# A change to a kernel

A Trainium2 kernel in raw Bass. Each change is traced through the code before it is run; then its result is given, and at the end why.

## The inputs

From the reference program:

~~~python
kernel_name = 'mk_seq_postln_d1_jaxref_r8_343fdb'
_drawn_inputs = setup_inputs
def setup_inputs(seed: int=0):
    np.random.seed(seed)
    _w = jnp.asarray
    def _L0_attn_setup():
        import jax, jax.numpy as jnp
        import numpy as np
        NUM_HEADS = 16
        HIDDEN = 128
        HEAD_DIM = HIDDEN // NUM_HEADS
        B, L = (2, 256)
        key = jax.random.key(seed)
        ks = jax.random.split(key, 5)
        scale = 1.0 / np.sqrt(HIDDEN)
        return {'x': jax.random.normal(ks[0], (B, L, HIDDEN), dtype=jnp.float32), 'Wq': jax.random.normal(ks[1], (HIDDEN, HIDDEN), dtype=jnp.float32) * scale, 'Wk': jax.random.normal(ks[2], (HIDDEN, HIDDEN), dtype=jnp.float32) * scale, 'Wv': jax.random.normal(ks[3], (HIDDEN, HIDDEN), dtype=jnp.float32) * scale, 'Wo': jax.random.normal(ks[4], (HIDDEN, HIDDEN), dtype=jnp.float32) * scale}
    _L0_attn_in = _L0_attn_setup()
    def _L0_ffn_setup():
        import jax, jax.numpy as jnp
        import numpy as np
        B, L, D = (2, 128, 128)
        HID, E, K = (256, 8, 2)
        key = jax.random.key(seed)
        ks = jax.random.split(key, 4)
        std = 0.02
        return {'x': jax.random.normal(ks[0], (B, L, D), dtype=jnp.float32), 'router_scale': jnp.ones((D,), dtype=jnp.float32), 'router_w': jax.random.normal(ks[1], (D, E), dtype=jnp.float32) * std, 'gating_w': jax.random.normal(ks[2], (E, 2, HID, D), dtype=jnp.float32) * std, 'linear_w': jax.random.normal(ks[3], (E, HID, D), dtype=jnp.float32) * std, 'per_expert_scale': jnp.ones((E,), dtype=jnp.float32)}
    _L0_ffn_in = _L0_ffn_setup()
    _d = {'L0_attn_x': _L0_attn_in['x'], 'L0_attn_Wq': _L0_attn_in['Wq'], 'L0_attn_Wk': _L0_attn_in['Wk'], 'L0_attn_Wv': _L0_attn_in['Wv'], 'L0_attn_Wo': _L0_attn_in['Wo'], 'L0_ffn_router_scale': _L0_ffn_in['router_scale'], 'L0_ffn_router_w': _L0_ffn_in['router_w'], 'L0_ffn_gating_w': _L0_ffn_in['gating_w'], 'L0_ffn_linear_w': _L0_ffn_in['linear_w'], 'L0_ffn_per_expert_scale': _L0_ffn_in['per_expert_scale']}
    _x0 = _d['L0_attn_x']
    _d['L0_attn_x'] = jax.random.normal(jax.random.fold_in(jax.random.key(seed), 1), (1, 2048, 128), dtype=_x0.dtype)
    del _x0
    return _d
def setup_inputs(seed=0):
    import zlib
    import numpy as np
    out = dict(_drawn_inputs(seed))
    spreads = {'L0_ffn_router_scale': (1.0, 0.6), 'L0_ffn_per_expert_scale': (1.0, 0.6)}
    factors = {'L0_attn_Wq': 3.459,
     'L0_ffn_router_w': 8.0,
     'L0_ffn_gating_w': 8.0,
     'L0_ffn_linear_w': 8.0}
    for name, (base, spread) in spreads.items():
        noise = np.random.default_rng([zlib.crc32(name.encode()), seed]).standard_normal(out[name].shape)
        drawn = base * np.exp(spread * noise) if base else spread * noise
        out[name] = jnp.asarray(drawn.astype(out[name].dtype))
    for name, factor in factors.items():
        out[name] = (out[name] * factor).astype(out[name].dtype)
    return out
~~~

## The kernel

This version passes the check below. Parts that the changes do not touch are left out, as marked.

~~~python
from contextlib import ExitStack
import concourse.bass as bass
from concourse import mybir
from concourse.alu_op_type import AluOpType as ALU
F32 = mybir.dt.float32
F32R = mybir.dt.float32r
I32 = mybir.dt.int32
U32 = mybir.dt.uint32
ACT = mybir.ActivationFunctionType
AX = mybir.AxisListType
P = 128
D = 128
T = 2048
CHUNKS = T // P
GROUP = 4
GROUPS = CHUNKS // GROUP
PAIR = 2
PAIRS = CHUNKS // PAIR
H, HD = 16, 8
HE = HD + 1
KV = H * HE * HD
HEADS = [(0, 6), (6, 12), (12, 16)]
E, K, HID = 8, 2, 256
HB = HID // P
REGION = T + P
SPARE = E * REGION
BUFS = 8
FULL = T * K // P
TILES = FULL + E - 1
ROUNDS, REST = divmod(TILES, BUFS)
NSPARE = TILES - FULL
PADS = E + NSPARE
ROW = D + 2
LN_EPS, RMS_EPS, DEN_MIN = 1e-5, 1e-6, 1e-6
BELOW = -3.0e38
CONST = {}
# ... lines 37 to 41 left out
NCONST = _at
class Steps:
    def __init__(self, eng, sem):
        self.eng, self.sem, self.base, self.n = eng, sem, 0, 0
    def start(self, base):
        self.base, self.n = base, 0
    def ready(self, last=0):
        self.eng.wait_ge(self.sem, self.base + self.n - last)
    def did(self, ins):
        ins.then_inc(self.sem, 1)
        self.n += 1
    def chain(self, ins):
        self.did(ins)
        self.ready()
def build(nc, xT, x, wqkv, wo, rw, rscale, pes, gate_w, lin_w, consts, out):
    zbuf = nc.dram_tensor("zbuf", (SPARE + NSPARE * P, ROW), F32, kind="Internal").ap()
    both = nc.dram_tensor("both", (K * T + PADS * P, D), F32, kind="Internal").ap()
    with ExitStack() as ctx:
        def sb(name, shape, dt=F32):
            return ctx.enter_context(nc.sbuf_tensor(name, shape, dt))
        def bank(name, shape):
            return ctx.enter_context(nc.psum_tensor(name, shape, F32))
        def sem(name):
            return ctx.enter_context(nc.semaphore(name))
        C = sb("C", [P, NCONST])
        def const(name):
            a, b = CONST[name]
            return C[:, a:b]
# ... lines 70 to 73 left out
        w_r = sb("w_r", [P, E])
# ... lines 75 to 95 left out
        pads = sb("pads", [P, PADS, ROW])
        zero = sb("zero", [P, H * HE])
        y = sb("y", [P, GROUP + 1, D])
        zs = sb("zs", [P, GROUP, D])
        junk = sb("junk", [P, 2, D])
        rows = sb("rows", [P, GROUP, K, ROW])
        zT = sb("zT", [P, GROUP, P])
        lgs = sb("lgs", [P, GROUP, E])
        ysum = sb("ysum", [P, GROUP])
        negm = sb("negm", [P, GROUP])
        ssq = sb("ssq", [P, GROUP])
        vare = sb("vare", [P, GROUP])
        rstd = sb("rstd", [P, GROUP])
# ... lines 109 to 114 left out
        R = {n: sb("r_" + n, [P, GROUP, E]) for n in names}
# ... lines 116 to 119 left out
        comb12 = sb("comb12", [P, K, GROUP, E])
        tok = sb("tok", [P, K * GROUP])
        rank = sb("rank", [P, 2, GROUP, E])
        base = sb("base", [P, GROUP + 1, E])
        pos12 = sb("pos12", [P, K, GROUP, E])
        slot_f = sb("slot_f", [P, K * GROUP])
        slot = sb("slot", [P, K * GROUP], I32)
        cnt_i = sb("cnt_i", [P, E], I32)
        nt_f = sb("nt_f", [P, E])
        nt_i = sb("nt_i", [P, E], I32)
        nt_s = sb("nt_s", [P, E], I32)
        ntile = sb("ntile", [P, E])
        cumA = sb("cumA", [P, E])
        cumB = sb("cumB", [P, E])
# ... lines 134 to 159 left out
        B = [bank(f"bank{i}", [P, 512]) for i in range(8)]
        qkv_ps = B[0]
        pre_ps = B[2:5]
        state_ps = B[5][:, 0:H * HE]
        turn_ps = B[1]
        qT_ps, oT_ps = B[1][:, 0:P], B[1][:, P:2 * P]
        inter_ps, rank_ps = B[6][:, 0:H * HE], B[6][:, 256:256 + 2 * GROUP * E]
        y_ps, lg_ps = B[7][:, 0:D], B[7][:, 256:256 + GROUP * E]
# ... lines 168 to 179 left out
        act_in = sem("act_in")
# ... lines 181 to 203 left out
        z_done = sem("z_done")
        zsq_done = sem("zsq_done")
        v_z_done = sem("v_z_done")
        v_zsq_done = sem("v_zsq_done")
        zTp_done = sem("zTp_done")
        zT_done = sem("zT_done")
        lg_done = sem("lg_done")
# ... lines 211 to 219 left out
        rows_done = sem("rows_done")
        route_done = sem("route_done")
        scattered = sem("scattered")
# ... lines 223 to 249 left out
        res_done = sem("res_done")
        res2_done = sem("res2_done")
        stored = sem("stored")
        pads_done = sem("pads_done")
        scatter_go = sem("scatter_go")
        dve_steps = sem("dve_steps")
        def exists(g, m):
            return not isinstance(g, int) or 0 <= GROUP * g + m < CHUNKS
        def groups(eng, step, start=lambda g: None):
            for m in range(-2, 2):
                step(0, m, None)
            for m in range(2, 6):
                step(0, m, None)
            with eng.Fori(1, GROUPS - 1) as g:
                start(g)
                for m in range(2, 6):
                    step(g, m, m - 2)
            start(GROUPS - 1)
            for m in range(2, 6):
                step(GROUPS - 1, m, m - 2)
        def at(k):
            return slice(k, k + 1) if isinstance(k, int) else bass.ds(k, 1)
        def after(eng, signal, count):
            if not (isinstance(count, int) and count <= 0):
                eng.wait_ge(signal, count)
        def tiles(eng, *stages):
            def step(k, n, rounds=0):
                for lag, stage in stages:
                    if not isinstance(k, int) or 0 <= k - lag < TILES:
                        stage(k - lag, (n - lag) % BUFS, rounds + (n - lag) // BUFS)
            for k in range(REST):
                step(k, k)
            with eng.Fori(0, ROUNDS) as i:
                for b in range(BUFS):
                    step(BUFS * i + (REST + b), REST + b, i)
            for k in range(TILES, TILES + max(lag for lag, _ in stages)):
                step(k, k)
        block = ctx.enter_context(nc.Block())
        @block.sync
        def _(sp):
# ... lines 290 to 293 left out
                    sp.dma_start(C[:, :], consts).then_inc(c_loaded, 16)
            sp.dma_start(w_o[:, :], wo).then_inc(wr_loaded, 16)
            sp.dma_start(w_rs[:, :], rscale).then_inc(z_saved, 16)
            sp.dma_start(pes_b[:, :], pes).then_inc(wr_loaded, 16)
            sp.dma_start(xs[:, :, :], x.rearrange("(c p) d -> p c d", p=P)).then_inc(x_loaded, 16)
            def save_z(g):
                if isinstance(g, int) and g == GROUPS - 1:
                    sp.wait_ge(z_done, GROUP * g + GROUP // 2)
                    sp.wait_ge(v_z_done, GROUP // 2)
                else:
                    sp.wait_ge(z_done, GROUP * g + GROUP)
                sp.dma_start(zall[:, bass.ds(GROUP * g, GROUP), :], zs[:, :, :]).then_inc(z_saved, 16)
            def load(g):
                for j in range(GROUP):
                    n = GROUP * g + j
                    sp.wait_ge(qkv_done, n - GROUP + 1)
                    sp.dma_start(xTs[:, j, :], xT[:, bass.ds(n * P, P)]).then_inc(xT_loaded[j], 16)
                if not isinstance(g, int):
                    save_z(g - 2)
# ... lines 313 to 325 left out
            for e in range(E):
                sp.reg_load(end, cnt_i[0:1, e:e + 1])
                at = sp.snap(end, min_val=0, max_val=SPARE - P)
                sp.dma_start(zbuf[bass.ds(at, P), :], pads[:, e, :]).then_inc(padded, 16)
            sp.dma_start(zbuf[SPARE:, :].rearrange("(b p) r -> p b r", p=P), pads[:, E:, :]).then_inc(padded, 16)
            sp.wait_ge(table_done, 1)
            first_rows = []
# ... lines 333 to 336 left out
            sp.wait_ge(padded, 16 * (E + 1))
            sp.wait_ge(scattered, 16 * (K * CHUNKS + 1))
            for b in range(BUFS):
                sp.dma_start(zin[:, b, :], zbuf[bass.ds(first_rows[b], P), :]).then_inc(zin_loaded[b], 16)
# ... lines 341 to 347 left out
            for k in range(BUFS * ROUNDS, TILES):
# ... lines 349 to 351 left out
                sp.wait_ge(placed[b], 16 * ROUNDS)
                sp.dma_start(zin[:, b, :], zbuf[bass.ds(at_row, P), :]).then_inc(zin_loaded[b], 16)
            for b in range(BUFS):
                sp.wait_ge(placed[b], 16 * (ROUNDS + (b < REST)))
# ... lines 356 to 367 left out
        def _(pool):
            pool.dma_start(w_r0[:, :], rw).then_inc(scattered, 16)
            pool.memset(v1[:, :, :], 1.0).then_inc(pool_set_up, 1)
            pool.memset(pads[:, :, :], 0.0).then_inc(pool_set_up, 1)
            pool.wait_ge(c_loaded, 16)
            pool.wait_ge(pool_set_up, 2)
            pool.tensor_copy(pads[:, :, D + 1].bitcast(I32), const("pad"))\
                .then_inc(pads_done, 1)
            def outer(g, m):
                n, s = GROUP * g + m, m % GROUP
                pool.wait_ge(phi_done, n + 1)
                after(pool, pre_done, 3 * (n - GROUP + 1))
                a = v1[:, s, :].rearrange("p (h e) -> p h e", e=HE).unsqueeze(3).to_broadcast([P, H, HE, HD])
                b = qk[:, s, D:2 * D].rearrange("p (h d) -> p h d", d=HD).unsqueeze(2).to_broadcast([P, H, HE, HD])
                pool.tensor_tensor(kv[:, s, :].rearrange("p (h e d) -> p h e d", e=HE, d=HD), a, b,
                                   ALU.mult).then_inc(kv_done, 1)
            def norm_pow(g):
                pool.wait_ge(vare_done, g + 1)
                pool.tensor_tensor(rstd[:, :], vare[:, :], const("half"), ALU.pow).then_inc(rstd_done, 1)
            def rms_pow(g):
                pool.wait_ge(zsqe_done, g + 1)
                pool.tensor_tensor(rrms[:, :], zsqe[:, :], const("half"), ALU.pow).then_inc(rrms_done, 1)
            def scatter(g, part=range(GROUP)):
                pool.wait_ge(route_done, g + 1)
                pool.wait_ge(rows_done, GROUP * g + GROUP)
                for j in part:
                    for r in range(K):
                        c = r * GROUP + j
                        pool.indirect_dma_start(
                            zbuf, bass.IndirectOffsetOnAxis(ap=slot[:, c:c + 1].bitcast(U32), axis=0),
                            rows[:, j, r, :], None).then_inc(scattered, 16)
            def step(g, m, route):
                if route == 0:
                    if g >= 2:
                        scatter(g - 2, (0,))
                    norm_pow(g - 1)
                if route == 2:
                    rms_pow(g - 1)
                if exists(g, m + 2):
                    outer(g, m + 2)
                if route == 0 and g >= 2:
                    scatter(g - 2, (1,))
                if route == 2 and g >= 2:
                    scatter(g - 2, (2, 3))
            for m in range(-2, 2):
                step(0, m, None)
            for g in range(GROUPS):
                for m in range(2, 6):
                    step(g, m, m - 2 if g else None)
            last = GROUPS - 1
            norm_pow(last)
            scatter(last - 1, (0, 1))
            rms_pow(last)
            scatter(last - 1, (2, 3))
            scatter(last)
            def place(k, b):
                pool.wait_ge(yout_done, k + 1)
                pool.sem_inc(scatter_go, 1)
                pool.indirect_dma_start(
                    both, bass.IndirectOffsetOnAxis(ap=zin[:, b, D + 1:D + 2].bitcast(U32), axis=0),
                    yout[:, b, :], None).then_inc(placed[b], 16)
            with pool.Fori(0, ROUNDS) as i:
                for b in range(BUFS):
# ... lines 431 to 433 left out
            def power(g):
                c = slice(PAIR * g, PAIR * g + PAIR)
                pool.wait_ge(fvar_done, g + 1)
                pool.tensor_tensor(frs[:, c], fvar[:, c], const("half")[:, 0:PAIR], ALU.pow).then_inc(frs_done, 1)
            for g in range(PAIRS):
                c = slice(PAIR * g, PAIR * g + PAIR)
                if g % 2:
                    pool.wait_ge(pl_loaded[g], 16)
                    pool.tensor_tensor(s1[:, c, :], pl[:, c, 0, :], pl[:, c, 1, :], ALU.add).then_inc(s1_done, 1)
                if g >= 2:
                    power(g - 2)
# ... lines 445 to 447 left out
        def _(pe):
            def project(g, m):
                n = GROUP * g + m
                pe.wait_ge(xT_loaded[m % GROUP], 16 * (g + m // GROUP + 1))
                after(pe, act_in, 3 * n)
                pe.matmul(qkv_ps[:, 0:3 * D], xTs[:, m % GROUP, :], w_qkv[:, :], start=True, stop=True)\
                  .then_inc(qkv_done, 1)
            def prefix(g, m):
                n, s = GROUP * g + m, m % GROUP
                pe.wait_ge(phi_done, n + 1)
                after(pe, oT_done, n - 1)
                pe.transpose(qT_ps, qk[:, s, 0:D], const("ident")).then_inc(qTp_done, 1)
                pe.wait_ge(kv_done, n + 1)
                for b, (h0, h1) in enumerate(HEADS):
                    after(pe, pre_used, 3 * (n - 1) + b + 1 if not isinstance(g, int) or n else 0)
                    c0, c1 = h0 * HE * HD, h1 * HE * HD
                    pe.matmul(pre_ps[b][:, 0:c1 - c0], const("tri"), kv[:, s, c0:c1], start=True, stop=True)\
                      .then_inc(pre_done, 1)
            def state(g, m):
                n, s = GROUP * g + m, m % GROUP
                pe.wait_ge(state_used, n + 1)
                pe.matmul(state_ps, qk[:, s, D:2 * D], v1[:, s, :], start=False, stop=False,
                          skip_group_check=True).then_inc(state_done, 1)
                pe.wait_ge(qT_done, n + 1)
                after(pe, inter_used, n)
                pe.matmul(inter_ps, qT[:, m % 2, :], state_m[:, m % 2, :], start=True, stop=True)\
                  .then_inc(inter_done, 1)
            def turn_o(g, m):
                n = GROUP * g + m
                pe.wait_ge(o_done, n + 1)
                pe.wait_ge(qT_done, n + 2 if exists(g, m + 1) else CHUNKS)
                pe.transpose(oT_ps, o[:, m % 2, :], const("ident")).then_inc(oTp_done, 1)
            def put_out(g, m):
                n = GROUP * g + m
                pe.wait_ge(oT_done, n + 1)
                after(pe, y_used, n)
                pe.matmul(y_ps, oT[:, m % 2, :], w_o[:, :], start=True, stop=False)
                pe.matmul(y_ps, const("ident"), xs[:, at(n), :].rearrange("p c d -> p (c d)"), start=False, stop=True).then_inc(y_done, 1)
            def turn_z(g):
                last = isinstance(g, int) and g == GROUPS - 1
                pe.wait_ge(z_done, GROUP * g + (GROUP // 2 if last else GROUP))
                for i in range(GROUP):
                    if last and i == GROUP // 2:
                        pe.wait_ge(v_z_done, GROUP // 2)
                    t = pe.transpose(turn_ps[:, i * P:(i + 1) * P], zs[:, i, :], const("ident"))
                t.then_inc(zTp_done, 1)
            def logits(g):
                pe.wait_ge(zT_done, g + 1)
                for i in range(GROUP):
                    t = pe.matmul(lg_ps[:, E * i:E * i + E], zT[:, i, :], w_r[:, :], start=True, stop=True)
                t.then_inc(lg_done, 1)
            def ranks(g):
                pe.wait_ge(ind_done, g + 1)
                flat = R["ind"][:, :, :].rearrange("p c e -> p (c e)")
                n = GROUP * E
                pe.matmul(rank_ps[:, 0:n], const("stri"), flat, start=True, stop=True).then_inc(rank_done, 1)
                pe.matmul(rank_ps[:, n:2 * n], const("ones"), flat, start=True, stop=True).then_inc(rank_done, 1)
            def clear_state():
                pe.wait_ge(c_loaded, 16)
                pe.wait_ge(set_up, 1)
                pe.matmul(state_ps, zero[:, 0:P], zero[:, :], start=True, stop=False, skip_group_check=True)\
                  .then_inc(state_zero, 1)
            pe.wait_ge(w_loaded, 16)
            def step(g, m, route):
                if route == 2:
                    if exists(g, m - 1):
                        prefix(g, m - 1)
                    if exists(g, m + 2):
                        project(g, m + 2)
                    pe.wait_ge(qT_done, GROUP * g + m if exists(g, m - 1) else CHUNKS)
                    turn_z(g - 1)
                    if exists(g, m - 1):
                        state(g, m - 1)
                    pe.wait_ge(y_used, GROUP * g + m - 2 if exists(g, m - 3) else CHUNKS)
                    logits(g - 1)
                    if exists(g, m - 2):
                        turn_o(g, m - 2)
                        pe.wait_ge(lgs_done, g)
                        put_out(g, m - 2)
                    return
                first = isinstance(g, int) and g == 0 and m == 1
                if exists(g, m + 2) and not first:
                    project(g, m + 2)
                if isinstance(g, int) and g == 0 and m == -1:
                    clear_state()
                if exists(g, m - 1):
                    prefix(g, m - 1)
                if first:
                    project(g, m + 2)
                if exists(g, m - 2):
                    turn_o(g, m - 2)
                if route == 3 and exists(g, m - 1):
                    pe.wait_ge(inter_used, GROUP * g + m - 1)
                    ranks(g - 1)
                    pe.wait_ge(rank_used, g)
                if exists(g, m - 1):
                    state(g, m - 1)
                if exists(g, m - 2):
                    if isinstance(g, int) and g == 0 and m == 2:
                        pe.wait_ge(set_up, 3)
                        pe.wait_ge(wr_loaded, 32)
                        pe.wait_ge(x_loaded, 16)
                    put_out(g, m - 2)
                if route == 3 and not exists(g, m - 1):
                    ranks(g - 1)
            groups(pe, step)
            last = GROUPS - 1
            turn_z(last)
            logits(last)
            ranks(last)
            expert = [pe.alloc_register(f"expert{b}") for b in range(4)]
            def look_up(k, b):
                pe.reg_load(expert[b % 4], tile_e[0:1, at(k)])
            def expert_of(b):
                return pe.snap(expert[b % 4], min_val=0, max_val=E - 1)
            def turn_in(k, b, rnd):
                pe.wait_ge(zin_loaded[b], 16 * (rnd + 1))
                pe.transpose(zinT_ps[b % 2][:, 0:P], zin[:, b, 0:D], const("ident")).then_inc(zinTp_done, 1)
            def gates(k, b, rnd):
                e = expert_of(b)
                hi, lo = w_hi[:, bass.ds(e, 1), :], w_lo[:, bass.ds(e, 1), :]
                hi, lo = (w.rearrange("p e h -> p (e h)") for w in (hi, lo))
                pe.wait_ge(zin_lo_done, k + 1)
                g = gate_ps[b % 2][:, :]
                pe.matmul(g, zin_hi[:, b % 2, :], hi, start=True, stop=False)
                pe.matmul(g, zin_hi[:, b % 2, :], lo, start=False, stop=False)
                pe.matmul(g, zin_lo[:, b % 2, :], hi, start=False, stop=True).then_inc(gate_done, 1)
                if not isinstance(k, int) or k + 1 < TILES:
                    look_up(k + 1, b + 1)
            def output(k, b, rnd):
                e = expert_of(b)
                pe.wait_ge(actT_done, k + 1)
                for h in range(HB):
                    mm = pe.matmul(yout_ps[b % 2][:, 0:D], actT[:, b % 2, h, :],
                                   w_l[:, bass.ds(e * (HB * D) + h * D, D)], start=(h == 0), stop=(h == HB - 1))
                mm.then_inc(yp_done, 1)
            def turn_act(k, b, rnd):
                pe.wait_ge(act_done, k + 1)
                for h in range(HB):
                    mm = pe.transpose(actT_ps[b % 2][:, h * P:(h + 1) * P], act[:, b % 2, h * P:(h + 1) * P],
                                      const("ident"))
                mm.then_inc(actTp_done, 1)
            pe.wait_ge(w_lo_done, E)
            pe.wait_ge(wl_loaded, 16)
            pe.wait_ge(table_done, 1)
            pe.wait_ge(route_done, GROUPS)
            look_up(0, 0)
            tiles(pe, (0, turn_in), (1, gates), (3, output), (2, turn_act))
        @block.scalar
        def _(ac):
            def inputs(g, m):
                n = GROUP * g + m
                ac.wait_ge(qkv_done, n + 1)
                after(ac, phi_done, n - 1)
                ac.activation(eqk[:, m % 2, :], qkv_ps[:, 0:2 * D], ACT.Exp).then_inc(act_in, 1)
                ac.activation(rqk[:, m % 2, :], qkv_ps[:, 0:2 * D], ACT.Relu).then_inc(act_in, 1)
                after(ac, state_done, n - GROUP + 1)
                after(ac, kv_done, n - GROUP + 1)
                ac.activation(v1[:, m % GROUP, :].rearrange("p (h e) -> p h e", e=HE)[:, :, 0:HD],
                              qkv_ps[:, 2 * D:3 * D].rearrange("p (h d) -> p h d", d=HD),
                              ACT.Copy).then_inc(act_in, 1)
            def copy_qT(g, m):
                n = GROUP * g + m
                ac.wait_ge(qTp_done, n + 1)
                after(ac, inter_done, n - 1)
                ac.copy(qT[:, m % 2, :], qT_ps).then_inc(qT_done, 1)
            def copy_oT(g, m):
                n = GROUP * g + m
                ac.wait_ge(oTp_done, n + 1)
                after(ac, y_done, n - 1)
                ac.copy(oT[:, m % 2, :], oT_ps).then_inc(oT_done, 1)
            def copy_y(g, m, aside):
                n, s = GROUP * g + m, m % GROUP
                ac.wait_ge(y_done, n + 1)
                after(ac, negm_done, g + m // GROUP)
                ac.activation(y[:, GROUP if aside else s, :], y_ps, ACT.Identity, accum_out=ysum[:, s:s + 1]).then_inc(y_used, 1)
            def spread(g):
                ac.wait_ge(negm_done, g + 1)
                after(ac, y_moved, g)
                for i in range(GROUP):
                    after(ac, ssq_done, GROUP * g + i)
                    ac.activation(junk[:, 0, :], y[:, i, :], ACT.Square, bias=negm[:, i:i + 1],
                                  accum_out=ssq[:, i:i + 1]).then_inc(ssq_done, 1)
            def normalise(g, chunks=range(GROUP)):
                ac.wait_ge(shift_done, g + 1)
                ac.wait_ge(rstd_done, g + 1)
                after(ac, rows_done, GROUP * g)
                ac.wait_ge(z_saved, 16 * (g + 1))
                for i in chunks:
                    ac.activation(zs[:, i, :], y[:, i, :], ACT.Identity, bias=shift[:, i:i + 1],
                                  scale=rstd[:, i:i + 1]).then_inc(z_done, 1)
            def move_y(g):
                ac.wait_ge(z_done, GROUP * g + GROUP)
                ac.wait_ge(y_used, GROUP * g + GROUP + 1)
                ac.copy(y[:, 0, :], y[:, GROUP, :]).then_inc(y_moved, 1)
            def squares(g, chunks=range(GROUP)):
                for i in chunks:
                    ac.wait_ge(z_done, GROUP * g + i + 1)
                    after(ac, zsq_done, GROUP * g + i)
                    ac.activation(junk[:, 1, :], zs[:, i, :], ACT.Square,
                                  accum_out=zsq[:, i:i + 1]).then_inc(zsq_done, 1)
            def copy_zT(g):
                ac.wait_ge(zTp_done, g + 1)
                ac.copy(zT[:, :, :].rearrange("p c t -> p (c t)"), turn_ps[:, :]).then_inc(zT_done, 1)
            def copy_logits(g):
                ac.wait_ge(lg_done, g + 1)
                ac.copy(lgs[:, :, :].rearrange("p c e -> p (c e)"), lg_ps).then_inc(lgs_done, 1)
            def fill_rows(g):
                if isinstance(g, int) and g == GROUPS - 1:
                    ac.wait_ge(v_z_done, GROUP // 2)
                ac.wait_ge(scattered, 16 * (K * GROUP * g + 1))
                for i in range(GROUP):
                    ac.activation(rows[:, i, :, 0:D], zs[:, i, :].unsqueeze(1).to_broadcast([P, K, D]),
                                  ACT.Copy).then_inc(rows_done, 1)
            def exp_logits(g):
                ac.wait_ge(dlog_done, g + 1)
                ac.activation(R["elog"][:, :, :], R["dlog"][:, :, :], ACT.Exp).then_inc(elog_done, 1)
            def split_weights(i):
                ac.wait_ge(wg_loaded[i], 16)
                for e in range(i * E // GROUP, (i + 1) * E // GROUP):
                    ac.copy(w_hi[:, e, :], w_g[:, e, :]).then_inc(w_hi_done, 1)
            ac.preload_act_table_set("exp_and_others")
            ac.wait_ge(pool_set_up, 1)
            def step(g, m, route):
                if route == 1:
                    if exists(g, m - 1):
                        copy_qT(g, m - 1)
                    if exists(g, m - 2):
                        copy_oT(g, m - 2)
                    normalise(g - 1)
                    if exists(g, m - 3):
                        move_y(g - 1)
                    if exists(g, m + 2):
                        inputs(g, m + 2)
                elif route == 2:
                    if exists(g, m - 1):
                        copy_qT(g, m - 1)
                    squares(g - 1)
                    copy_zT(g - 1)
                    if exists(g, m + 2):
                        inputs(g, m + 2)
                    copy_logits(g - 1)
                    if exists(g, m - 2):
                        copy_oT(g, m - 2)
                else:
                    if exists(g, m + 2):
                        inputs(g, m + 2)
                    if exists(g, m - 1):
                        copy_qT(g, m - 1)
                    if exists(g, m - 2):
                        copy_oT(g, m - 2)
                if route == 0:
                    spread(g - 1)
                if exists(g, m - 2):
                    copy_y(g, m - 2, route == 0)
                if route == 2:
                    exp_logits(g - 1)
                if route == 3:
                    if not exists(g, m - 1):
                        spread(g)
                    fill_rows(g - 1)
                if isinstance(g, int) and g == 0 and m >= 2:
                    split_weights(m - 2)
            groups(ac, step)
            last = GROUPS - 1
            ahead = range(GROUP // 2)
            normalise(last, ahead)
            squares(last, ahead)
            copy_zT(last)
            copy_logits(last)
            exp_logits(last)
            ac.preload_act_table_set("gelu_apprx_tanh_and_others")
            fill_rows(last)
            def split_zin(k, b, rnd):
                ac.wait_ge(zinTp_done, k + 1)
                ac.copy(zin_hi[:, b % 2, :], zinT_ps[b % 2][:, 0:P]).then_inc(zin_hi_done, 1)
            def gelu_gate(k, b, rnd):
                ac.wait_ge(gate_done, k + 1)
                ac.activation(gelu[:, b % 2, :], gate_ps[b % 2][:, 0:HID], ACT.Gelu_apprx_tanh).then_inc(gelu_done, 1)
            def copy_actT(k, b, rnd):
                ac.wait_ge(actTp_done, k + 1)
                ac.copy(actT[:, b % 2, :, :].rearrange("p h t -> p (h t)"), actT_ps[b % 2][:, 0:HID])\
                  .then_inc(actT_done, 1)
            tiles(ac, (0, split_zin), (1, gelu_gate), (2, copy_actT))
            def spread2(g):
                ac.wait_ge(fneg_done, g + 1)
                for i in range(PAIR * g, PAIR * g + PAIR):
                    if i:
                        ac.wait_ge(fssq_done, i)
                    ac.activation(junk[:, 0, :], s2[:, i, :], ACT.Square, bias=fneg[:, i:i + 1],
                                  accum_out=fssq[:, i:i + 1]).then_inc(fssq_done, 1)
            def scale2(g):
                i = PAIR * g + 1
                ac.wait_ge(fshift_done, g + 1)
                ac.wait_ge(frs_done, g + 1)
                ac.activation(res[:, i, :], s2[:, i, :], ACT.Identity, bias=fshift[:, i:i + 1],
                              scale=frs[:, i:i + 1]).then_inc(res2_done, 1)
# ... lines 745 to 751 left out
        def _(ve):
# ... lines 753 to 762 left out
            def heads(t, n=H):
                return t.rearrange("p (h e) -> p h e", e=HE)
            def features(g, m):
                n, s = GROUP * g + m, m % GROUP
                ve.wait_ge(act_in, 3 * (n + 1))
                after(ve, state_done, n - GROUP + 1)
                after(ve, kv_done, n - GROUP + 1)
                ve.scalar_tensor_tensor(out=qk[:, s, :], in0=eqk[:, m % 2, :], scalar=1.0, in1=rqk[:, m % 2, :],
                                        op0=ALU.min, op1=ALU.add).then_inc(phi_done, 1)
            def mask_state(g, m):
                n = GROUP * g + m
                if isinstance(g, int) and n < 1:
                    ve.wait_ge(state_zero, 1)
                else:
                    ve.wait_ge(state_done, n)
                after(ve, inter_done, n - 1)
                ve.tensor_tensor(state_m[:, m % 2, :], state_ps, const("block"), ALU.mult).then_inc(state_used, 1)
# ... lines 780 to 819 left out
            def by_token(t):
                return t.unsqueeze(2).to_broadcast([P, GROUP, E])
            def by_rank(t):
                return t.unsqueeze(1).to_broadcast([P, K, GROUP, E])
            def tt(out, a, b, op, last=0):
                st.ready(last)
                st.did(ve.tensor_tensor(out, a, b, op))
            def ts(out, a, s1, s2, op0, op1=None, last=0):
                st.ready(last)
                st.did(ve.tensor_scalar(out, a, s1, s2, op0) if op1 is None else
                       ve.tensor_scalar(out, a, s1, s2, op0, op1))
            def reduce(out, a, op, last=0):
                st.ready(last)
                st.did(ve.tensor_reduce(out, a, AX.X, op))
            def inverse(out, a, last=0):
                st.ready(last)
                st.did(ve.reciprocal(out, a))
            def copy(out, a, last=0):
                st.ready(last)
                st.did(ve.tensor_copy(out, a))
            desc = const("desc").rearrange("p (c e) -> p c e", e=E)
            A = {n: t[:, :, :] for n, t in R.items()} | {n: t[:, :] for n, t in R1.items()}
            rank_of, tot_of = rank[:, 0], rank[:, 1]
            def mean_and_variance(g, i):
                if i == 1:
                    ve.wait_ge(y_used, GROUP * g + GROUP)
                    ve.tensor_scalar(negm[:, :], ysum[:, :], -1.0 / D, None, ALU.mult).then_inc(negm_done, 1)
                if i == 4:
                    ve.wait_ge(ssq_done, GROUP * g + GROUP)
                    ve.tensor_scalar(vare[:, :], ssq[:, :], 1.0 / D, LN_EPS, ALU.mult, ALU.add)\
                      .then_inc(vare_done, 1)
                if i == 8:
                    ve.wait_ge(rstd_done, g + 1)
                    ve.wait_ge(negm_done, g + 1)
                    ve.tensor_tensor(shift[:, :], negm[:, :], rstd[:, :], ALU.mult).then_inc(shift_done, 1)
            def choose(g, i):
                if i == 1:
                    if isinstance(g, int) and g == GROUPS - 1:
                        ve.wait_ge(zsq_done, GROUP * g + GROUP // 2)
                        ve.wait_ge(v_zsq_done, GROUP // 2)
                    else:
                        ve.wait_ge(zsq_done, GROUP * g + GROUP)
                    ve.tensor_scalar(zsqe[:, :], zsq[:, :], D * RMS_EPS, None, ALU.add).then_inc(zsqe_done, 1)
                if i == 3:
                    ve.wait_ge(lgs_done, g + 1)
                    ve.wait_ge(rrms_done, g + 1)
                    tt(A["logit"], lgs[:, :, :], by_token(rrms[:, :]), ALU.mult)
                if i == 4:
                    reduce(A["m1"], A["logit"], ALU.max)
                    tt(A["eq1"], A["logit"], by_token(A["m1"]), ALU.is_equal)
                if i == 5:
                    tt(A["key1"], A["eq1"], desc, ALU.mult)
                    reduce(A["k1"], A["key1"], ALU.max)
                if i == 6:
                    tt(A["ind1"], desc, by_token(A["k1"]), ALU.is_equal)
                    ve.tensor_tensor(A["dlog"], A["logit"], by_token(A["m1"]), ALU.subtract).then_inc(dlog_done, 1)
                    st.ready()
                    st.did(ve.scalar_tensor_tensor(out=A["rest"], in0=A["ind1"], scalar=BELOW, in1=A["logit"],
                                                   op0=ALU.mult, op1=ALU.add))
                if i == 7:
                    reduce(A["m2"], A["rest"], ALU.max)
                    tt(A["eq2"], A["rest"], by_token(A["m2"]), ALU.is_equal)
                if i == 8:
                    tt(A["key2"], A["eq2"], desc, ALU.mult)
                    reduce(A["k2"], A["key2"], ALU.max)
                    tt(A["ind2"], desc, by_token(A["k2"]), ALU.is_equal)
                    st.ready()
                    ve.tensor_tensor(A["ind"], A["ind1"], A["ind2"], ALU.add).then_inc(ind_done, 1)
            def weigh_and_place(g, i):
                if i == 0:
# ... lines 890 to 914 left out
                    tt(A["combs"], A["comb"], pes_b[:, :].unsqueeze(1).to_broadcast([P, GROUP, E]), ALU.mult, last=1)
                    tt(base[:, 4, :], tot_of[:, 3, :], base[:, 3, :], ALU.add, last=1)
                if i == 7:
                    tt(comb12[:, :, :, :], by_rank(A["combs"]), ind12[:, :, :, :], ALU.mult, last=1)
                    tt(A["pos"], rank_of, base[:, 0:GROUP, :], ALU.add, last=1)
                if i == 8:
                    ve.wait_ge(scattered, 16 * (K * GROUP * g + 1))
                    reduce(rows[:, :, :, D].rearrange("p c r -> p r c"), comb12[:, :, :, :], ALU.add, last=1)
                    tt(pos12[:, :, :, :], by_rank(A["pos"]), ind12[:, :, :, :], ALU.mult, last=1)
                    copy(rows[:, :, :, D + 1].bitcast(I32).rearrange("p c r -> p r c"),
                         tok[:, :].rearrange("p (r c) -> p r c", c=GROUP), last=1)
                    reduce(slot_f[:, :].rearrange("p (r c) -> p r c", c=GROUP), pos12[:, :, :, :], ALU.add, last=1)
                    ts(tok[:, :], tok[:, :], float(K * GROUP * P), None, ALU.add, last=1)
                    copy(slot[:, :], slot_f[:, :], last=1)
                    st.ready()
                    ve.tensor_copy(base[:, 0, :], base[:, GROUP, :]).then_inc(route_done, 1)
            parts = (mean_and_variance, lambda g, i: None, choose, weigh_and_place)
            def step(g, m, route):
                def between(i):
                    if route is not None:
                        parts[route](g - 1, i)
                if route == 0 and (not isinstance(g, int) or g > 1):
                    ve.wait_ge(route_done, g - 1)
                if exists(g, m - 1):
                    attend(g, m - 1, between)
                else:
                    if exists(g, m + 2):
                        features(g, m + 2)
                    if isinstance(g, int) and g == 0 and m == 0:
                        mask_state(0, 0)
                    for i in range(9):
                        if route == 3 and i in (2, 8):
                            mean_and_variance(g, i // 2)
                        between(i)
            ROUTE_STEPS = 12 + 21
# ... lines 950 to 952 left out
            st.start(lead + ROUTE_STEPS * last)
            ve.wait_ge(route_done, last)
            mean_and_variance(last, 8)
            behind = range(GROUP // 2, GROUP)
            ve.wait_ge(shift_done, GROUPS)
            ve.wait_ge(rows_done, GROUP * last)
            ve.wait_ge(z_saved, 16 * (last + 1))
            for i in behind:
                ve.tensor_scalar(zs[:, i, :], y[:, i, :], rstd[:, i:i + 1], shift[:, i:i + 1], ALU.mult,
                                 ALU.add).then_inc(v_z_done, 1)
            for i in behind:
                ve.wait_ge(v_z_done, i - GROUP // 2 + 1)
                if i > GROUP // 2:
                    ve.wait_ge(v_zsq_done, i - GROUP // 2)
                ve.scalar_tensor_tensor(out=junk[:, 0, :], in0=zs[:, i, :], scalar=1.0, in1=zs[:, i, :],
                                        op0=ALU.mult, op1=ALU.mult,
                                        accum_out=zsq[:, i:i + 1]).then_inc(v_zsq_done, 1)
            for part in parts[1:]:
                for i in range(9):
                    part(last, i)
            ve.wait_ge(route_done, GROUPS)
            assert st.n == ROUTE_STEPS, st.n
            ve.tensor_copy(cnt_i[:, :], base[:, 0, :]).then_inc(cnt_done, 1)
            st.chain(ve.scalar_tensor_tensor(out=nt_f[:, :], in0=base[:, 0, :], scalar=float(P - 1),
                                             in1=const("ebase"), op0=ALU.add, op1=ALU.subtract))
            st.chain(ve.tensor_copy(nt_i[:, :], nt_f[:, :]))
            st.chain(ve.tensor_scalar(nt_s[:, :], nt_i[:, :], P.bit_length() - 1, None, ALU.arith_shift_right))
# ... lines 980 to 1005 left out
            def rest_zin(k, b, rnd):
                ve.wait_ge(zin_hi_done, k + 1)
                ve.tensor_tensor(zin_lo[:, b % 2, :], zinT_ps[b % 2][:, 0:P], zin_hi[:, b % 2, :].bitcast(F32),
                                 ALU.subtract).then_inc(zin_lo_done, 1)
            def activate(k, b, rnd):
                ve.wait_ge(gelu_done, k + 1)
                ve.scalar_tensor_tensor(out=act[:, b % 2, :], in0=gelu[:, b % 2, :], scalar=zin[:, b, D:D + 1],
                                        in1=gate_ps[b % 2][:, HID:2 * HID], op0=ALU.mult, op1=ALU.mult)\
                  .then_inc(act_done, 1)
            def take(k, b, rnd):
                ve.wait_ge(yp_done, k + 1)
                ve.tensor_copy(yout[:, b, :], yout_ps[b % 2][:, 0:D]).then_inc(yout_done, 1)
            tiles(ve, (0, rest_zin), (3, take), (1, activate))
            ve.wait_ge(z_saved, 16 * (GROUPS + 1))
            def total(g):
                c = slice(PAIR * g, PAIR * g + PAIR)
                if g % 2:
                    ve.wait_ge(s1_done, g // 2 + 1)
                else:
                    ve.wait_ge(pl_loaded[g], 16)
                    ve.tensor_tensor(s1[:, c, :], pl[:, c, 0, :], pl[:, c, 1, :], ALU.add).then_inc(s1v_done, 1)
                    ve.wait_ge(s1v_done, g // 2 + 1)
                for i in range(PAIR * g, PAIR * g + PAIR):
                    ve.scalar_tensor_tensor(out=s2[:, i, :], in0=s1[:, i, :], scalar=1.0, in1=zall[:, i, :],
                                            op0=ALU.mult, op1=ALU.add,
                                            accum_out=fsum[:, i:i + 1]).then_inc(fsum_done, 1)
            def means(g):
                c = slice(PAIR * g, PAIR * g + PAIR)
                ve.wait_ge(fsum_done, PAIR * (g + 1))
                ve.tensor_scalar(fneg[:, c], fsum[:, c], -1.0 / D, None, ALU.mult).then_inc(fneg_done, 1)
            def variances(g):
                c = slice(PAIR * g, PAIR * g + PAIR)
                ve.wait_ge(fssq_done, PAIR * (g + 1))
                ve.tensor_scalar(fvar[:, c], fssq[:, c], 1.0 / D, LN_EPS, ALU.mult, ALU.add).then_inc(fvar_done, 1)
            def scale(g):
                i = PAIR * g
                ve.wait_ge(frs_done, g + 1)
                ve.wait_ge(fneg_done, g + 1)
                ve.tensor_tensor(fshift[:, i + 1:i + 2], fneg[:, i + 1:i + 2], frs[:, i + 1:i + 2],
                                 ALU.mult).then_inc(fshift_done, 1)
                ve.tensor_scalar(res[:, i, :], s2[:, i, :], fneg[:, i:i + 1], frs[:, i:i + 1], ALU.add,
                                 ALU.mult).then_inc(res_done, 1)
# ... lines 1048 to 1057 left out
def constants():
# ... lines 1059 to 1061 left out
    def put(name, v):
        a, b = CONST[name]
        c[:, a:b] = v
# ... lines 1065 to 1069 left out
    put("desc", np.tile(E - np.arange(E), GROUP)[None, :])
# ... lines 1071 to 1076 left out
def kernel(**inputs):
# ... lines 1078 to 1097 left out
    args = [nc.dram_tensor("in_" + k, v.shape, F32, kind="ExternalInput").ap() for k, v in arrays.items()]
    out = nc.dram_tensor("out_0", (T, D), F32, kind="ExternalOutput").ap()
# ... lines 1100 to 1103 left out
~~~

## The check

Each version is built for the chip and then run in the instruction-level simulator with its race detector on. The run must end, and the outputs must be finite and agree with the reference within bounds. A version can fail by a data race, a semaphore race, a deadlock, NaN or inf, wrong values, a read of memory that it has not written, or a refusal by the build. The simulator fills memory that was never written with NaN and refuses most reads of bytes that still belong to an earlier tile.

## Change 1, to the kernel above

~~~diff
--- before.py
+++ after.py
@@ -99,6 +99,7 @@
         zs = sb("zs", [P, GROUP, D])
         junk = sb("junk", [P, 2, D])
         rows = sb("rows", [P, GROUP, K, ROW])
+        last_rows = sb("last_rows", [P, GROUP, K, ROW])
         zT = sb("zT", [P, GROUP, P])
         lgs = sb("lgs", [P, GROUP, E])
         ysum = sb("ysum", [P, GROUP])
@@ -124,6 +125,7 @@
         pos12 = sb("pos12", [P, K, GROUP, E])
         slot_f = sb("slot_f", [P, K * GROUP])
         slot = sb("slot", [P, K * GROUP], I32)
+        last_slot = sb("last_slot", [P, K * GROUP], I32)
         cnt_i = sb("cnt_i", [P, E], I32)
         nt_f = sb("nt_f", [P, E])
         nt_i = sb("nt_i", [P, E], I32)
@@ -253,6 +255,12 @@
         pads_done = sem("pads_done")
         scatter_go = sem("scatter_go")
         dve_steps = sem("dve_steps")
+        def is_last(g):
+            return isinstance(g, int) and g == GROUPS - 1
+        def rows_of(g):
+            return last_rows if is_last(g) else rows
+        def slot_of(g):
+            return last_slot if is_last(g) else slot
         def exists(g, m):
             return not isinstance(g, int) or 0 <= GROUP * g + m < CHUNKS
         def groups(eng, step, start=lambda g: None):
@@ -297,7 +305,7 @@
             sp.dma_start(pes_b[:, :], pes).then_inc(wr_loaded, 16)
             sp.dma_start(xs[:, :, :], x.rearrange("(c p) d -> p c d", p=P)).then_inc(x_loaded, 16)
             def save_z(g):
-                if isinstance(g, int) and g == GROUPS - 1:
+                if is_last(g):
                     sp.wait_ge(z_done, GROUP * g + GROUP // 2)
                     sp.wait_ge(v_z_done, GROUP // 2)
                 else:
@@ -389,13 +397,13 @@
                 pool.tensor_tensor(rrms[:, :], zsqe[:, :], const("half"), ALU.pow).then_inc(rrms_done, 1)
             def scatter(g, part=range(GROUP)):
                 pool.wait_ge(route_done, g + 1)
-                pool.wait_ge(rows_done, GROUP * g + GROUP)
                 for j in part:
+                    pool.wait_ge(rows_done, GROUP * g + j + 1)
                     for r in range(K):
                         c = r * GROUP + j
                         pool.indirect_dma_start(
-                            zbuf, bass.IndirectOffsetOnAxis(ap=slot[:, c:c + 1].bitcast(U32), axis=0),
-                            rows[:, j, r, :], None).then_inc(scattered, 16)
+                            zbuf, bass.IndirectOffsetOnAxis(ap=slot_of(g)[:, c:c + 1].bitcast(U32), axis=0),
+                            rows_of(g)[:, j, r, :], None).then_inc(scattered, 16)
             def step(g, m, route):
                 if route == 0:
                     if g >= 2:
@@ -416,9 +424,9 @@
                     step(g, m, m - 2 if g else None)
             last = GROUPS - 1
             norm_pow(last)
-            scatter(last - 1, (0, 1))
+            scatter(last - 1, (0,))
             rms_pow(last)
-            scatter(last - 1, (2, 3))
+            scatter(last - 1, (1, 2, 3))
             scatter(last)
             def place(k, b):
                 pool.wait_ge(yout_done, k + 1)
@@ -484,16 +492,29 @@
                 pe.matmul(y_ps, oT[:, m % 2, :], w_o[:, :], start=True, stop=False)
                 pe.matmul(y_ps, const("ident"), xs[:, at(n), :].rearrange("p c d -> p (c d)"), start=False, stop=True).then_inc(y_done, 1)
             def turn_z(g):
-                last = isinstance(g, int) and g == GROUPS - 1
-                pe.wait_ge(z_done, GROUP * g + (GROUP // 2 if last else GROUP))
+                pe.wait_ge(z_done, GROUP * g + GROUP)
                 for i in range(GROUP):
-                    if last and i == GROUP // 2:
-                        pe.wait_ge(v_z_done, GROUP // 2)
                     t = pe.transpose(turn_ps[:, i * P:(i + 1) * P], zs[:, i, :], const("ident"))
                 t.then_inc(zTp_done, 1)
             def logits(g):
                 pe.wait_ge(zT_done, g + 1)
                 for i in range(GROUP):
+                    t = pe.matmul(lg_ps[:, E * i:E * i + E], zT[:, i, :], w_r[:, :], start=True, stop=True)
+                t.then_inc(lg_done, 1)
+            def turn_last_z():
+                pe.wait_ge(z_done, CHUNKS - GROUP // 2)
+                for i in range(GROUP // 2):
+                    t = pe.transpose(turn_ps[:, i * P:(i + 1) * P], zs[:, i, :], const("ident"))
+                t.then_inc(zTp_done, 1)
+                pe.wait_ge(v_z_done, GROUP // 2)
+                pe.wait_ge(act_in, 3 * CHUNKS)
+                for i in range(GROUP // 2, GROUP):
+                    t = pe.transpose(qkv_ps[:, i * P:(i + 1) * P], zs[:, i, :], const("ident"))
+                t.then_inc(zTp_done, 1)
+            def last_logits():
+                for i in range(GROUP):
+                    if i % (GROUP // 2) == 0:
+                        pe.wait_ge(zT_done, GROUPS + i // (GROUP // 2))
                     t = pe.matmul(lg_ps[:, E * i:E * i + E], zT[:, i, :], w_r[:, :], start=True, stop=True)
                 t.then_inc(lg_done, 1)
             def ranks(g):
@@ -552,8 +573,8 @@
                     ranks(g - 1)
             groups(pe, step)
             last = GROUPS - 1
-            turn_z(last)
-            logits(last)
+            turn_last_z()
+            last_logits()
             ranks(last)
             expert = [pe.alloc_register(f"expert{b}") for b in range(4)]
             def look_up(k, b):
@@ -649,15 +670,22 @@
             def copy_zT(g):
                 ac.wait_ge(zTp_done, g + 1)
                 ac.copy(zT[:, :, :].rearrange("p c t -> p (c t)"), turn_ps[:, :]).then_inc(zT_done, 1)
+            def copy_last_zT():
+                for half, turned in enumerate((turn_ps, qkv_ps)):
+                    chunks = slice(half * GROUP // 2, (half + 1) * GROUP // 2)
+                    ac.wait_ge(zTp_done, GROUPS + half)
+                    ac.copy(zT[:, chunks, :].rearrange("p c t -> p (c t)"),
+                            turned[:, chunks.start * P:chunks.stop * P]).then_inc(zT_done, 1)
             def copy_logits(g):
                 ac.wait_ge(lg_done, g + 1)
                 ac.copy(lgs[:, :, :].rearrange("p c e -> p (c e)"), lg_ps).then_inc(lgs_done, 1)
             def fill_rows(g):
-                if isinstance(g, int) and g == GROUPS - 1:
+                if is_last(g):
                     ac.wait_ge(v_z_done, GROUP // 2)
-                ac.wait_ge(scattered, 16 * (K * GROUP * g + 1))
+                else:
+                    ac.wait_ge(scattered, 16 * (K * GROUP * g + 1))
                 for i in range(GROUP):
-                    ac.activation(rows[:, i, :, 0:D], zs[:, i, :].unsqueeze(1).to_broadcast([P, K, D]),
+                    ac.activation(rows_of(g)[:, i, :, 0:D], zs[:, i, :].unsqueeze(1).to_broadcast([P, K, D]),
                                   ACT.Copy).then_inc(rows_done, 1)
             def exp_logits(g):
                 ac.wait_ge(dlog_done, g + 1)
@@ -713,7 +741,7 @@
             ahead = range(GROUP // 2)
             normalise(last, ahead)
             squares(last, ahead)
-            copy_zT(last)
+            copy_last_zT()
             copy_logits(last)
             exp_logits(last)
             ac.preload_act_table_set("gelu_apprx_tanh_and_others")
@@ -854,7 +882,7 @@
                     ve.tensor_tensor(shift[:, :], negm[:, :], rstd[:, :], ALU.mult).then_inc(shift_done, 1)
             def choose(g, i):
                 if i == 1:
-                    if isinstance(g, int) and g == GROUPS - 1:
+                    if is_last(g):
                         ve.wait_ge(zsq_done, GROUP * g + GROUP // 2)
                         ve.wait_ge(v_zsq_done, GROUP // 2)
                     else:
@@ -918,16 +946,18 @@
                     tt(comb12[:, :, :, :], by_rank(A["combs"]), ind12[:, :, :, :], ALU.mult, last=1)
                     tt(A["pos"], rank_of, base[:, 0:GROUP, :], ALU.add, last=1)
                 if i == 8:
-                    ve.wait_ge(scattered, 16 * (K * GROUP * g + 1))
-                    reduce(rows[:, :, :, D].rearrange("p c r -> p r c"), comb12[:, :, :, :], ALU.add, last=1)
+                    to = rows_of(g)
+                    if not is_last(g):
+                        ve.wait_ge(scattered, 16 * (K * GROUP * g + 1))
+                    reduce(to[:, :, :, D].rearrange("p c r -> p r c"), comb12[:, :, :, :], ALU.add, last=1)
                     tt(pos12[:, :, :, :], by_rank(A["pos"]), ind12[:, :, :, :], ALU.mult, last=1)
-                    copy(rows[:, :, :, D + 1].bitcast(I32).rearrange("p c r -> p r c"),
+                    copy(to[:, :, :, D + 1].bitcast(I32).rearrange("p c r -> p r c"),
                          tok[:, :].rearrange("p (r c) -> p r c", c=GROUP), last=1)
                     reduce(slot_f[:, :].rearrange("p (r c) -> p r c", c=GROUP), pos12[:, :, :, :], ALU.add, last=1)
                     ts(tok[:, :], tok[:, :], float(K * GROUP * P), None, ALU.add, last=1)
-                    copy(slot[:, :], slot_f[:, :], last=1)
-                    st.ready()
-                    ve.tensor_copy(base[:, 0, :], base[:, GROUP, :]).then_inc(route_done, 1)
+                    copy(base[:, 0, :], base[:, GROUP, :], last=1)
+                    st.ready(2)
+                    ve.tensor_copy(slot_of(g)[:, :], slot_f[:, :]).then_inc(route_done, 1)
             parts = (mean_and_variance, lambda g, i: None, choose, weigh_and_place)
             def step(g, m, route):
                 def between(i):
@@ -970,7 +1000,7 @@
             for part in parts[1:]:
                 for i in range(9):
                     part(last, i)
-            ve.wait_ge(route_done, GROUPS)
+            st.ready()
             assert st.n == ROUTE_STEPS, st.n
             ve.tensor_copy(cnt_i[:, :], base[:, 0, :]).then_inc(cnt_done, 1)
             st.chain(ve.scalar_tensor_tensor(out=nt_f[:, :], in0=base[:, 0, :], scalar=float(P - 1),
~~~

### Trace

1. The hunks in order.
 - New SBUF `last_rows` [P,4,2,130] F32 and `last_slot` [P,8] I32; helpers `is_last`, `rows_of`, `slot_of`.
 - `save_z`: only the spelling of its test.
 - `scatter`: the `rows_done` wait moves into the loop over j; source and offsets are chosen by group.
 - Pool tail: chunk 1 of `scatter(last - 1)` moves behind `rms_pow(last)`.
 - `turn_z` loses its last-group branch; `turn_last_z` and `last_logits` are added (B[0], B[1], B[7], `zTp_done`, `zT_done`).
 - ACT: `copy_last_zT` is added; `fill_rows` drops the `scattered` wait for the last group.
 - DVE: `choose` is respelled; `weigh_and_place` step 8 writes `to`, drops the `scattered` wait for the last group, and swaps the final `slot` and `base` copies with a new wait, `st.ready(2)`.
 - DVE tail: `ve.wait_ge(route_done, GROUPS)` becomes `st.ready()`.

2. Space and names. Growth is 4·2·130·4 = 4160 bytes plus 32 bytes per partition, small beside the Trainium skill's roughly 208 KiB of usable SBUF. The helpers are defined before the engine blocks. Inside `Fori` g is not an int, so `is_last` is False. The unrolled step with g = 3 routes group g-1 = 2, also False. Only explicit calls with `last` reach the new buffers.

3. Who writes `last_rows` before `scatter(3)` reads all 130 columns? `fill_rows(last)` writes 0:128 of chunk i and brings `rows_done` to 13, 14, 15, 16. DVE writes column 128 with `reduce(to[:, :, :, D]...)` and column 129 with `copy(to[:, :, :, D + 1]...)`. Pool waits `route_done` 4, then `rows_done` 12+j+1. `last_slot` is written by the very instruction that increments `route_done`. Every byte has a writer under its new name.

4. Does the per-chunk wait hold in earlier groups? For g = 1, j = 0 the wait is 5, and the fifth increment is `fill_rows(1)` with i = 0, which wrote exactly chunk 0. ACT is strict FIFO by the Trainium skill's PSUM page, and these increments come from ACT alone. For j = 3 the wait is 8, the old value. Chunk and count match.

5. DVE step 8, with steps counted from its entry: (1) reduce column D, (2) `pos12`, (3) copy column D+1, (4) reduce `slot_f`, (5) advance `tok`, (6) copy `base`. `ready(2)` waits for base + n - 2, so through (4). Is `slot_f` complete before the slot copy? Yes, it is (4). Are the two row columns complete before `route_done`? They are (1) and (3), both covered. The Trainium skill's Vector page warns that a same-engine read-after-write needs a semaphore; `st.ready(2)` is that semaphore.

6. The slot copy, which raises `route_done`, does not wait for (5) and (6). Who reads `tok` and `base[:, 0, :]` next? The following group's `weigh_and_place`, after that group's choose chain. Its first tracked operation, `logit`, calls `st.ready(0)` with n = 0, which waits for the group's starting base. At the tail that is printed as `st.start(lead + ROUTE_STEPS * last)`: all 33 steps of every earlier group, including the newly counted base copy. The in-loop start is among lines left out; the tail form fixes its stride at 33.

7. Does the step count change? Before, the slot copy counted and the base copy did not; now it is the reverse. Still six counted in step 8, so `assert st.n == ROUTE_STEPS` keeps 33. In the tail `st.ready()` waits for all 33, including `base`, before `cnt_i` copies it. The slot copy may still be running, but the printed DVE tail does not read `last_slot`; its reader is Pool, through `route_done`. The new base copy waits for (4), so the earlier readers of `base[:, 0, :]`, the sum chain and `A["pos"]`, are complete.

8. WAR on the reused buffers. For groups 0 to 2 both `scattered` waits remain: before group 2's writes the count is 16·17 = 272, which is the `rw` load plus 16 scatters. Dropping the wait for group 3 exposes only fresh memory. Scatters of group 2 may now be in flight together with those of group 3. Their sources differ, and their destination rows come from ranks added to the running `base`, so the rows are distinct. SP's pad writes may also meet group 2's scatters; the pads begin at the final counts in `cnt_i`, past the token rows, and could already run beside group 3's scatters. SP's final wait of 16·33 still covers every scatter.

9. Pool order at the tail: `norm_pow(3)`, one chunk of `scatter(2)`, `rms_pow(3)`, the other three chunks, `scatter(3)`. `scatter(2, (0,))` needs `route_done` 3 and `rows_done` 9, both produced inside `groups` before the tails. `rms_pow` needs `zsqe_done` 4, which needs z from ACT and DVE; those need `rstd`, given by `norm_pow` first. No wait there looks ahead to `scatter(2)`'s later chunks, so no cycle appears.

10. `turn_last_z`, first half: `z_done` ≥ 14 is 12 + 2, two chunks from ACT. It writes B[1] columns 0:256, which held `qT_ps` and `oT_ps`. PE already waited `qT_done` 16 in `state` and `oT_done` 16 in `put_out`, so both ACT readers are finished. `zTp_done` goes 3 to 4.

11. Second half: does B[0] columns 256:512 collide with a reader? `qkv_ps` is read by three ACT instructions per chunk, each incrementing `act_in`; the total is 48, and `pe.wait_ge(act_in, 3 * CHUNKS)` is 48. Bank width 512 holds the range; columns 384:512 are newly written before being read. ACT meanwhile reads B[1], another bank, so there is no collision as the Trainium skill's PSUM page defines it. `v_z_done` 2 covers zs chunks 2 and 3. `zTp_done` becomes 5.

12. `copy_last_zT`: half 0 uses slice(0,2), columns 0:256 of `turn_ps`, waiting for 4; half 1 uses slice(2,4), columns 256:512 of `qkv_ps`, waiting for 5. The values match step 10 and step 11. `zT_done` becomes 4, then 5; `last_logits` waits 4 at i = 0 and 5 at i = 2. Overwriting zT is safe against `logits(2)`, because `copy_logits(2)` on ACT waited `lg_done` 3.

13. `last_logits` writes B[7] after only half of zT is copied. Might ACT still be reading `y_ps` in B[7]? ACT's last `copy_y` and `copy_logits(2)` precede the half-0 copy in its FIFO, so `zT_done` 4 proves both finished. ACT then reads B[0] and waits `lg_done` 4, raised by the fourth matmul. `start=True` clears bits only; no sum is open in that bank after `put_out(15)`.

14. Later reuse of B[0] by the expert phase: which bank `zinT_ps` takes is left out. PE itself waited `zT_done` 5 before logits 2, so the ACT read of B[0] is over before any later PE write.

15. Is there a cycle through the halves? ACT waits for zTp 5, which needs DVE's `v_z_done`; DVE needs `rows_done` 12 and `z_saved` 64, both from group 2, plus `shift_done`. Nothing there needs ACT past its squares. DVE's next need, `lgs_done` 4, comes after the copies. The chain runs forward.

16. Forecast: no fault found. The riskiest new access is the transposes into B[0], closed by `pe.wait_ge(act_in, 3 * CHUNKS)`; next is the weaker `st.ready(2)`, closed by the count in step 5. Residual risk lies in the left-out lines and in scatters of two groups in flight together. The version is expected to pass.

Verdict before the run: it passes the check (chance of passing: 87 in 100).

### Result

The version passed the check.

## Why change 1 passed

A near version failed with a data race:

~~~text
RaceCondition: Single-core race (core 0)
WRITE(slot) without proper synchronization with prior op READ(slot) that updates scattered to 288, but this WRITE only waited on scattered >= 272.
Prior Instruction I-638 :  PL DMACopy out=[dt.float32@zbuf_set:[[130, 18304], [1, 130]]] in=[dt.float32@rows_set:[[1040, 128], [1, 130]], dt.uint32@slot_set:[[8, 128], [1, 1]], R[Pool_last_index_636]] queue=qPoolDynamic mode=Copy oob_is_err=True cce_op=AluOpType.bypass single_packet=False ant_dge_precooked=False  update:S[scattered]+=16
[cut]
~~~

From that version to this one:

~~~diff
--- before.py
+++ after.py
@@ -126,4 +126,5 @@
         slot_f = sb("slot_f", [P, K * GROUP])
         slot = sb("slot", [P, K * GROUP], I32)
+        last_slot = sb("last_slot", [P, K * GROUP], I32)
         cnt_i = sb("cnt_i", [P, E], I32)
         nt_f = sb("nt_f", [P, E])
@@ -259,4 +260,6 @@
         def rows_of(g):
             return last_rows if is_last(g) else rows
+        def slot_of(g):
+            return last_slot if is_last(g) else slot
         def exists(g, m):
             return not isinstance(g, int) or 0 <= GROUP * g + m < CHUNKS
@@ -400,5 +403,5 @@
                         c = r * GROUP + j
                         pool.indirect_dma_start(
-                            zbuf, bass.IndirectOffsetOnAxis(ap=slot[:, c:c + 1].bitcast(U32), axis=0),
+                            zbuf, bass.IndirectOffsetOnAxis(ap=slot_of(g)[:, c:c + 1].bitcast(U32), axis=0),
                             rows_of(g)[:, j, r, :], None).then_inc(scattered, 16)
             def step(g, m, route):
@@ -955,5 +958,5 @@
                     copy(base[:, 0, :], base[:, GROUP, :], last=1)
                     st.ready(2)
-                    ve.tensor_copy(slot[:, :], slot_f[:, :]).then_inc(route_done, 1)
+                    ve.tensor_copy(slot_of(g)[:, :], slot_f[:, :]).then_inc(route_done, 1)
             parts = (mean_and_variance, lambda g, i: None, choose, weigh_and_place)
             def step(g, m, route):
~~~

The removed order is the delicate place. For the last group the change drops `ve.wait_ge(scattered, 16 * (K * GROUP * g + 1))`. With g = 3 that wait would have been 16·25 = 400, that is, every scatter of groups 0 to 2 finished. Nothing else printed makes DVE wait for group 2's scatters before step 8 of the last group, and Pool now issues chunks 1 to 3 of them after `rms_pow(last)`.

So every buffer those scatters still read must be left alone. `rows_of` does that for the row data. `slot_of` does it for the offsets, through `ve.tensor_copy(slot_of(g)[:, :], slot_f[:, :])` and the scatter's `ap=slot_of(g)[:, c:c + 1]`.

The near version had `last_rows` but still wrote `slot[:, :]` in every group. Its message says the WRITE(slot) waited only on `scattered >= 272`, while I-638 reads slot and brings `scattered` to 288. 272 is 16·17, group 2's own wait. 288 is 16·18, the first scatter of group 2. The unordered write is therefore likely group 3's. The rule comes from the message: an engine's write needs proper synchronization with the completion of a prior DMA that reads its bytes, for example by a wait for its completion count. Overwritten offsets could likely send group 2's rows to wrong places on a chip (not run).

The trace in hindsight. The forecast was right. Step 8 decided it: "Dropping the wait for group 3 exposes only fresh memory", which holds because step 3 gives both `last_rows` and `last_slot` their own writer and reader. It did not single out the offset buffer as the danger, and step 16 ranked the transposes into B[0] and `st.ready(2)` higher.

Recounted: 272 = 16·17, 16·33 for the final wait, six tracked operations in step 8, `act_in` 48, `zTp_done` 4 and 5.

Step 6 rested partly on the left-out in-loop start, and step 8's pad remark on partly printed waits; step 14 holds whichever bank `zinT_ps` takes. The pass settles these doubts for the checker, including two groups' scatters in flight together; it settles nothing for the chip.

To carry over. When a change drops a wait on DMA completion because one buffer got a second copy, list every operand those DMAs read, offset lists included, and check that each one the later code writes has its own copy or still has a wait.
